# A change to a kernel

A Trainium2 kernel in Tile for eight cores. Each change is traced through the code before it is run; then its result is given, and at the end why.

## The inputs

From the reference program:

~~~python
kernel_name = 'mk_recurrent_d1_jaxref_r8_216fce'
_drawn_inputs = setup_float32
def setup_float32(seed: int=0):
    np.random.seed(seed)
    _w = jnp.asarray
    def _L0_attn_setup():
        import jax, jax.numpy as jnp
        import numpy as np
        B, T, C, H = (2, 256, 256, 16)
        HD = C // H
        BASE = 10000.0
        def _rope_tables(seq_len, d):
            p = jnp.arange(d // 2, dtype=jnp.float32)
            theta = jnp.power(BASE, -2.0 ** p / d)
            pos = jnp.arange(1, seq_len + 1, dtype=jnp.float32)[:, None]
            c = pos * theta
            ang = jnp.concatenate([c, c], axis=-1)
            return (jnp.cos(ang), jnp.sin(ang))
        def _rope(x):
            d = x.shape[-1]
            cos, sin = _rope_tables(x.shape[-2], d)
            half = d // 2
            x_rot = jnp.concatenate([-x[..., half:], x[..., :half]], axis=-1)
            return x * cos + x_rot * sin
        key = jax.random.key(0)
        k1, k2, k3 = jax.random.split(key, 3)
        x = jax.random.normal(k1, (B, T, C), dtype=jnp.float32)
        Wqkv = jax.random.normal(k2, (3 * C, C), dtype=jnp.float32) * 0.02
        bqkv = jnp.zeros((3 * C,), dtype=jnp.float32)
        Wo = jax.random.normal(k3, (C, C), dtype=jnp.float32) * 0.02
        bo = jnp.zeros((C,), dtype=jnp.float32)
        return {'x': x, 'Wqkv': Wqkv, 'bqkv': bqkv, 'Wo': Wo, 'bo': bo}
    _L0_attn_in = _L0_attn_setup()
    def _L0_ffn_setup():
        import math
        import jax, jax.numpy as jnp
        import numpy as np
        DIM = 256
        RANK = 8
        B, T = (4, 512)
        def _orthogonal(key, n):
            a = jax.random.normal(key, (n, n), dtype=jnp.float32)
            q, r = jnp.linalg.qr(a)
            q = q * jnp.sign(jnp.diagonal(r))[None, :]
            return q
        key = jax.random.key(0)
        kx, kf = jax.random.split(key)
        x = jax.random.normal(kx, (B, T, DIM), dtype=jnp.float32)
        fkeys = jax.random.split(kf, RANK)
        factors = jnp.stack([_orthogonal(fkeys[r], DIM) * (r + 1) ** (-0.5) for r in range(RANK)])
        bias = jnp.zeros((DIM,), dtype=jnp.float32)
        return {'x': x, 'factors': factors, 'bias': bias}
    _L0_ffn_in = _L0_ffn_setup()
    _d = {'L0_attn_x': _L0_attn_in['x'], 'L0_attn_Wqkv': _L0_attn_in['Wqkv'], 'L0_attn_bqkv': _L0_attn_in['bqkv'], 'L0_attn_Wo': _L0_attn_in['Wo'], 'L0_attn_bo': _L0_attn_in['bo'], 'L0_ffn_factors': _L0_ffn_in['factors'], 'L0_ffn_bias': _L0_ffn_in['bias']}
    _x0 = _d['L0_attn_x']
    _d['L0_attn_x'] = jax.random.normal(jax.random.fold_in(jax.random.key(0), 1), (4, 512, 256), dtype=_x0.dtype)
    del _x0
    return _d
def setup_float32(seed=0):
    import zlib
    import numpy as np
    out = dict(_drawn_inputs(seed))
    spreads = {'L0_attn_bqkv': (0.0, 0.754), 'L0_attn_bo': (0.0, 0.397), 'L0_ffn_bias': (0.0, 0.8)}
    factors = {'L0_attn_Wqkv': 8.0, 'L0_attn_Wo': 4.974}
    for name, (base, spread) in spreads.items():
        noise = np.random.default_rng([zlib.crc32(name.encode()), seed]).standard_normal(out[name].shape)
        drawn = base * np.exp(spread * noise) if base else spread * noise
        out[name] = jnp.asarray(drawn.astype(out[name].dtype))
    for name, factor in factors.items():
        out[name] = (out[name] * factor).astype(out[name].dtype)
    return out
def setup_inputs():
    return {k: jnp.asarray(v).astype(jnp.bfloat16) for k, v in setup_float32(0).items()}
~~~

## The kernel

This version passes the check below.

~~~python
import numpy as np
import ml_dtypes
import concourse.bass as bass
from concourse import mybir
from concourse.libnrt import PhysicalAddress, get_dma_mask_from_physical, logical_to_physical_core_id
F32 = mybir.dt.float32
BF = mybir.dt.bfloat16
F16 = mybir.dt.float16
AF = mybir.ActivationFunctionType
OP = mybir.AluOpType
AX = mybir.AxisListType
PSUM = bass.MemoryType.PSUM
POOL = mybir.EngineType.Pool
MROW = 22
def input_shard_spec():
    return {"L0_attn_x": (("core_a", "core_b"), None, None)}
def _consts():
    ident = np.eye(128)
    sel = np.zeros((128, 256))
    for h in range(8):
        base = (h // 4) * 128 + (h % 4) * 32
        for e in range(16):
            sel[h * 16 + e, base + e] = 1.0
        for d in range(8):
            sel[h * 16 + d + 8, base + 16 + d] = -1.0
            sel[h * 16 + d, base + 16 + d + 8] = 1.0
    for j in range(8):
        sel[:, 32 * j + MROW] = 0.0
    dup = np.zeros((128, 128))
    for a in range(128):
        for b in range(128):
            if a // 32 == b // 32 and a % 16 == b % 16 and a % 32 != MROW and b % 32 != MROW:
                dup[a, b] = 0.25
    neg = np.zeros((128, 4))
    neg[MROW::32, 2:] = -1.0
    p = np.arange(8, dtype=np.float32)
    theta = np.power(np.float32(10000.0), (-(np.float32(2.0) ** p) / np.float32(16))).astype(np.float32)
    pos = np.arange(1, 513, dtype=np.float32)[:, None]
    c = (pos * theta).astype(np.float32)
    ang = np.concatenate([c, c], axis=-1).astype(np.float64)
    tab = np.zeros((128, 512))
    for j in range(4):
        tab[32 * j:32 * j + 16] = np.cos(ang).T
        tab[32 * j + 16:32 * j + 32] = np.sin(ang).T
        tab[32 * j + MROW] = 1.0
    mains, tabs = [], []
    for par in range(2):
        row = np.concatenate([np.arange(par, 128, 2), np.arange(1 - par, 128, 2)])
        perm = np.zeros((128, 128))
        perm[row, np.arange(128)] = 1.0
        mask = np.where(row[None, :] > row[:, None], -1.0e30, 0.0)
        mains.append(np.concatenate([ident, sel, dup, mask, perm, neg], axis=1))
        tabs.append(tab.reshape(128, 4, 128)[:, :, row].reshape(128, 512))
    return np.stack(mains).astype(ml_dtypes.bfloat16), np.stack(tabs).astype(np.float16)
def _peer(arm, r):
    base = arm.logical - arm.logical % 8
    phys = logical_to_physical_core_id(base + r, arm.node_id_4)
    here = int(arm) % 128
    return (PhysicalAddress.from_phys(phys, node_id=arm.node_id_4), get_dma_mask_from_physical(here, phys),
            bin(get_dma_mask_from_physical(phys, here)).count("1"))
def kernel(tc, ins, outs):
    nc = tc.nc
    x = ins["L0_attn_x"]
    wqkv, bqkv = ins["L0_attn_Wqkv"], ins["L0_attn_bqkv"]
    wo, bo = ins["L0_attn_Wo"], ins["L0_attn_bo"]
    fac, fb = ins["L0_ffn_factors"], ins["L0_ffn_bias"]
    out = outs[0]
    main_np, tab_np = _consts()
    main_d = nc.inline_tensor(main_np, name="c_main")
    tab_d = nc.inline_tensor(tab_np, name="c_tab")
    hp_g = nc.gpsimd.partition_id() % 2
    hp_s = nc.sync.partition_id() % 2
    hp_a = nc.scalar.partition_id() % 2
    with tc.tile_pool(name="sb", bufs=1) as sb, \
            tc.tile_pool(name="p1", bufs=2, space=PSUM) as pp1, \
            tc.tile_pool(name="p2", bufs=3, space=PSUM) as pp2, \
            tc.tile_pool(name="pym", bufs=1, space=PSUM) as pym:
        xr = sb.tile([128, 4, 256], BF, name="xr")
        cm = sb.tile([128, 772], BF, name="cm")
        wr = sb.tile([128, 3, 256], BF, name="wr")
        bcol = sb.tile([128, 4], BF, name="bcol")
        tab = sb.tile([128, 512], F16, name="tab")
        fr = sb.tile([128, 2, 8, 256], BF, name="fr")
        wor = sb.tile([128, 2, 2, 128], BF, name="wor")
        fbr = sb.tile([128, 256], BF, name="fbr")
        bor = sb.tile([128, 256], BF, name="bor")
        xq = sb.tile([128, 2, 256], BF, name="xq")
        xv = x.rearrange("one (t p) c -> p (one t) c", p=128)
        nc.sync.dma_start(out=xr[:, 0:2], in_=xv[:, 0:2])
        nc.sync.dma_start(out=xr[:, 2:4], in_=xv[:, 2:4])
        nc.scalar.dma_start(out=cm[:], in_=main_d[bass.ds(hp_a, 1), :, :].rearrange("o p c -> p (o c)"))
        wv_ = wqkv.rearrange("(s two p) c -> p s two c", two=2, p=128)
        nc.sync.dma_start(out=wr[:], in_=wv_[:, :, bass.ds(hp_s, 1), :].rearrange("p s o c -> p s (o c)"))
        bv_ = bqkv.rearrange("(s two p) -> p s two", two=2, p=128)
        nc.scalar.dma_start(out=bcol[:, 0:3], in_=bv_[:, :, bass.ds(hp_a, 1)].rearrange("p s o -> p (s o)"), allow_slow_non_contiguous=True)
        nc.scalar.dma_start(out=tab[:], in_=tab_d[bass.ds(hp_a, 1), :, :].rearrange("o p c -> p (o c)"))
        fv = fac.rearrange("r (cc p) e -> p cc r e", p=128)
        for k in range(2):
            for cc in range(2):
                nc.sync.dma_start(out=fr[:, cc, 4 * k:4 * k + 4], in_=fv[:, cc, 4 * k:4 * k + 4])
        for cc in range(2):
            wo_ = wo.rearrange("(r p) (two c) -> p r two c", p=128, two=2)[:, :, bass.ds(hp_s if cc == 0 else 1 - hp_s, 1), :]
            nc.sync.dma_start(out=wor[:, :, cc, :], in_=wo_.rearrange("p r o c -> p r (o c)"))
        ident = cm[:, 0:128]
        sel = cm[:, 128:384]
        dup = cm[:, 384:512]
        mask = cm[:, 512:640]
        perm = cm[:, 640:768]
        neg = cm[:, 768:772]
        ones = sb.tile([128, 128], BF, name="ones")
        half = sb.tile([128, 128], BF, name="half")
        mxp = [[sb.tile([128, 128], BF, name=f"mxp{t}{g}") for g in range(2)] for t in range(4)]
        vt = sb.tile([128, 4, 8, 17], BF, name="vt")
        maskw = sb.tile([128, 512], BF, name="maskw")
        eps = sb.tile([128, 1], F32, name="eps")
        gat = {1: sb.tile([128, 8, 256], BF, name="gat1"), 3: sb.tile([128, 8, 256], BF, name="gat3"), 0: sb.tile([128, 8, 256], BF, name="gat0")}
        yr = {1: sb.tile([128, 64], BF, name="yr1"), 3: sb.tile([128, 128], BF, name="yr3"), 0: sb.tile([128, 64], BF, name="yr0")}
        yt = {1: sb.tile([128, 2, 64], BF, name="yt1"), 3: sb.tile([128, 2, 128], BF, name="yt3"), 0: sb.tile([128, 2, 64], BF, name="yt0")}
        nc.gpsimd.memset(vt[:, :, :, 16:17], 1.0)
        nc.gpsimd.memset(fbr[:], 0.0)
        nc.gpsimd.memset(bor[:], 0.0)
        nc.gpsimd.memset(ones[:], 1.0)
        nc.gpsimd.memset(half[:], 0.5)
        nc.gpsimd.memset(maskw[:, 0:384], 0.0)
        nc.gpsimd.tensor_copy(maskw[:, 384:512], mask)
        nc.gpsimd.dma_start(out=bcol[:, 3:4], in_=bqkv.rearrange("(s two p) -> p s two", two=2, p=128)[:, 2, bass.ds(1 - hp_g, 1)],
                            allow_slow_non_contiguous=True)
        for t2 in range(2):
            nc.gpsimd.dma_start(
                out=xq[64 * t2:64 * t2 + 64],
                in_=x.rearrange("one (tp t2 q hh) c -> t2 q (one tp) hh c", tp=2, t2=2, hh=2)[t2][:, :, bass.ds(hp_g, 1), :].rearrange("q a o c -> q a (o c)"))
        nc.gpsimd.dma_start(out=fbr[0:1, :], in_=fb[:].unsqueeze(0))
        nc.gpsimd.dma_start(out=bor[0:1, :], in_=bo[:].unsqueeze(0))
        for k in (1, 3, 0):
            nc.gpsimd.memset(gat[k][:].bitcast(F32), 0.0)
        def wrow(s, cc):
            return wr[:, s, cc * 128:(cc + 1) * 128]
        wqk = sb.tile([128, 2, 2, 256], BF, name="wqk")
        wv = sb.tile([128, 2, 128], BF, name="wv")
        wot = sb.tile([128, 2, 256], BF, name="wot")
        bpos = sb.tile([128, 4], F32, name="bpos")
        xn = sb.tile([128, 4, 256], BF, name="xn")
        st = sb.tile([128, 4, 6], F32, name="st")
        mv = sb.tile([128, 4, 2], F32, name="mv")
        rs = sb.tile([128, 4], F32, name="rs")
        xnt = sb.tile([128, 2, 512], BF, name="xnt")
        xno = sb.tile([128, 2, 2, 128], BF, name="xno")
        qs = sb.tile([128, 2, 512], BF, name="qs")
        ks = sb.tile([128, 2, 512], BF, name="ks")
        qd = sb.tile([128, 2, 512], BF, name="qd")
        fsum = sb.tile([128, 2, 256], BF, name="fsum")
        th = sb.tile([128, 2, 256], F32, name="th")
        hh = sb.tile([128, 2, 256], F32, name="hh")
        g2t = sb.tile([128, 2, 256], F32, name="g2t")
        xg = sb.tile([128, 2, 256], F32, name="xg")
        cb = sb.tile([128, 256], F32, name="cb")
        junk = [sb.tile([128, 512], BF, name=f"junk{i}") for i in range(4)]
        zer = sb.tile([128, 512], BF, name="zer")
        ym = pym.tile([128, 512], F32, name="ym")
        fps = ym[:].rearrange("p (a b) -> p a b", a=2)
        qp2 = ym[:, 136:392]
        def fill(n_):
            for _ in range(n_):
                nc.tensor.matmul(ym[:], zer[:, 0:128], zer[:], start=True, stop=True)
        def stat(t):
            nc.vector.bn_stats(st[:, t], xr[:, t])
        def aggr(t):
            nc.vector.bn_aggr(mv[:, t], st[:, t])
        def rstd(hf):
            hs = slice(2 * hf, 2 * hf + 2)
            nc.scalar.activation(rs[:, hs], mv[:, hs, 1], AF.Sqrt, bias=eps[:])
            nc.vector.reciprocal(rs[:, hs], rs[:, hs])
        def norm(t):
            nc.vector.tensor_scalar(xn[:, t], xr[:, t], mv[:, t, 0:1], rs[:, t:t + 1], OP.subtract, OP.mult)
        def xtr(hf):
            xp = pp2.tile([128, 2, 256], F32, tag="s2", name="xp")
            for t in range(2):
                for cc in range(2):
                    nc.tensor.matmul(xp[:, cc, t * 128:(t + 1) * 128], xn[:, 2 * hf + t, cc * 128:(cc + 1) * 128], perm, start=True, stop=True)
            nc.scalar.copy(xnt[:, :, 256 * hf:256 * hf + 256], xp[:])
        def proj(s, hf):
            c = slice(256 * hf, 256 * hf + 256)
            if hf == 0:
                pj = pp1.tile([128, 2, 512], F32, tag="s1", name="pj")
                pjs = [pj[:, g, 0:256] for g in range(2)]
            else:
                pjs = [pp2.tile([128, 256], F32, tag="s2", name="pj")[:] for g in range(2)]
            for g in range(2):
                for cc in range(2):
                    nc.tensor.matmul(pjs[g], wqk[:, s, cc, g * 128:(g + 1) * 128], xnt[:, cc, c],
                                     start=(cc == 0), stop=(cc == 1))
            return pjs
        def rope(s, hf, pjs):
            c = slice(256 * hf, 256 * hf + 256)
            dst = (qs, ks)[s]
            for g in range(2):
                nc.vector.scalar_tensor_tensor(dst[:, g, c], pjs[g], bpos[:, 2 * s + g:2 * s + g + 1], tab[:, c], OP.add, OP.mult)
        def double(hf):
            c = slice(256 * hf, 256 * hf + 256)
            qdp = pp2.tile([128, 2, 256], F32, tag="s2", name="qdp")
            for g in range(2):
                nc.tensor.matmul(qdp[:, g], dup, qs[:, g, c], start=True, stop=True)
            nc.scalar.copy(qd[:, :, c], qdp[:])
        def vproj(hf):
            vps = pp2.tile([128, 2, 128], F32, tag="s2", name="vps")
            for kl in range(2):
                kb = 2 * hf + kl
                for cc in range(2):
                    nc.tensor.matmul(vps[:, kl], xnt[:, cc, kb * 128:(kb + 1) * 128], wv[:, cc], start=(cc == 0), stop=(cc == 1))
            nc.scalar.copy(vt[:, 2 * hf:2 * hf + 2, :, 0:16], vps[:].rearrange("p k (h d) -> p k h d", h=8))
        def fadd(r0, r1):
            for r in range(r0, r1):
                nc.tensor.matmul(fps, ident, fr[:, :, r, :], start=(r == 0), stop=(r == 7))
            if r1 == 8:
                nc.scalar.mul(fsum[:], fps, float(1.0 / np.sqrt(8.0)))
        def gate1():
            for cc in range(2):
                nc.gpsimd.tensor_copy(xno[:, cc].rearrange("p tp (t2 q) -> p (tp t2) q", t2=2),
                                      xnt[:, cc].rearrange("p (t hh q) -> p t hh q", hh=2, q=64)[:, :, 0, :])
            hps = pp2.tile([128, 2, 256], F32, tag="s2", name="hps")
            for tp in range(2):
                for cc in range(2):
                    nc.tensor.matmul(hps[:, tp], xno[:, cc, tp], fsum[:, cc], start=(cc == 0), stop=False)
                nc.tensor.matmul(hps[:, tp], ones[:], fbr[:], start=False, stop=True)
            nc.scalar.activation(th[:], hps[:], AF.Tanh, scale=0.5)
            nc.scalar.copy(hh[:], hps[:])
            nc.gpsimd.tensor_tensor(th[:], th[:], hh[:], OP.mult)
            nc.gpsimd.tensor_tensor(g2t[:], th[:], hh[:], OP.add)
        def wotr():
            wps = pp2.tile([128, 2, 256], BF, tag="s2", name="wps")
            for cc in range(2):
                for rb in range(2):
                    nc.tensor.transpose(wps[:, cc, rb * 128:(rb + 1) * 128], wor[:, rb, cc], ident)
            nc.scalar.mul(wot[:], wps[:], 0.5)
        def gate2():
            cps = pp2.tile([128, 256], F32, tag="s2", name="cps")
            for cc in range(2):
                nc.tensor.matmul(cps[:], bcol[:, 2 + cc:3 + cc].to_broadcast([128, 128]), wot[:, cc], start=(cc == 0), stop=False)
            nc.tensor.matmul(cps[:], half[:], bor[:], start=False, stop=True)
            nc.scalar.copy(cb[:], cps[:])
            nc.gpsimd.tensor_tensor(xg[:], g2t[:], cb[:].unsqueeze(1).to_broadcast([128, 2, 256]), OP.mult)
            nc.gpsimd.tensor_tensor(xg[:], xg[:], xq[:], OP.add)
        units = [(1, (0, 1)), (2, (0,)), (2, (1,)), (3, (0,)), (3, (1,)), (0, (0, 1))]
        n = len(units)
        s1t, s2t, qd2, pts = {}, {}, {}, {}
        def S1(i, p):
            t, gs = units[i]
            nk = 128 * (t + 1)
            ps = pp1.tile([128, 2, 512], F32, tag="s1", name="s1")
            for gi, g in enumerate(gs):
                for j in (2 * p, 2 * p + 1):
                    r = slice(32 * j, 32 * j + 32)
                    s1t[i, g, j] = ps[:, j % 2, gi * nk:gi * nk + nk]
                    nc.tensor.matmul(s1t[i, g, j], qd[r, g, 128 * t:128 * t + 128], ks[r, g, 0:nk],
                                     start=True, stop=True)
        def red(i, p):
            t, gs = units[i]
            nk = 128 * (t + 1)
            for j in (2 * p, 2 * p + 1):
                for g in gs:
                    nc.vector.tensor_tensor_reduce(junk[j][:, 0:nk], s1t[i, g, j], maskw[:, 512 - nk:512], 1.0, -3.0e38, OP.add, OP.max,
                                                   mxp[t][g][:, 32 * j + MROW:32 * j + MROW + 1])
        def qmax(i):
            t, gs = units[i]
            ng = len(gs)
            for gi, g in enumerate(gs):
                o_ = qp2[:, gi * 128:gi * 128 + 128]
                nc.tensor.matmul(o_, dup, qs[:, g, 128 * t:128 * t + 128], start=True, stop=False)
                nc.tensor.matmul(o_, mxp[t][g][:], ident, start=False, stop=True)
            qd2[i] = sb.tile([128, ng, 128], BF, name=f"qd2{i}")
            nc.scalar.copy(qd2[i][:].rearrange("p g q -> p (g q)"), qp2[:, 0:128 * ng])
            pts[i] = sb.tile([128, 4, ng, 128 * (t + 1)], BF, name=f"pt{i}")
        def S2(i, js):
            t, gs = units[i]
            nk = 128 * (t + 1)
            for j in js:
                s2t[i, j] = pp2.tile([128, 512], F32, tag="s2", name="s2")
            for gi, g in enumerate(gs):
                for kb in range(t + 1):
                    for j in js:
                        r = slice(32 * j, 32 * j + 32)
                        c0 = gi * nk + 128 * kb
                        nc.tensor.matmul(s2t[i, j][:, c0:c0 + 128], ks[r, g, kb * 128:(kb + 1) * 128], qd2[i][r, gi, :],
                                         start=(gi == 0 and kb == 0), stop=True, skip_group_check=True)
            for j in js:
                for gi in range(len(gs)):
                    c0 = gi * nk + 128 * t
                    nc.tensor.matmul(s2t[i, j][:, c0:c0 + 128], mask, ident, start=False, stop=True, skip_group_check=True)
        def expo(i, j):
            t, gs = units[i]
            w = 128 * (t + 1) * len(gs)
            nc.scalar.activation(pts[i][:, j].rearrange("p g k -> p (g k)"), s2t[i, j][:, 0:w], AF.Exp)
        yv = ym[:, 0:136].rearrange("p (h d) -> p h d", h=8)
        def pv(i, j):
            t, gs = units[i]
            for gi, g in enumerate(gs):
                for kb in range(t + 1):
                    nc.tensor.matmul(yv[:, 4 * g + j, :], pts[i][:, j, gi, kb * 128:(kb + 1) * 128], vt[:, kb, 4 * g + j, :],
                                     start=(kb == 0), stop=(kb == t), skip_group_check=True)
        grp = {1: (1,), 2: (2, 3), 3: (2, 3), 0: (0,)}
        ybs = {}
        def fin1a(t):
            rl = sb.tile([128, 8], F32, name=f"rl{t}")
            nc.vector.reciprocal(rl[:], yv[:, :, 16])
            yb = ybs[t] = sb.tile([128, 8, 16], BF, name=f"yb{t}")
            nc.vector.tensor_tensor(yb[:], yv[:, :, 0:16], rl[:].unsqueeze(2).to_broadcast([128, 8, 16]), OP.mult)
        def fin1b(t):
            ytp = pp2.tile([128, 2, 64], F32, tag="s2", name="ytp")
            nc.tensor.matmul(ytp[:].rearrange("p a b -> p (a b)"), ybs[t][:].rearrange("p h d -> p (h d)"), ident, start=True, stop=True)
            k = grp[t][-1]
            c0 = 64 * grp[t].index(t)
            nc.scalar.copy(yt[k][:, :, c0:c0 + 64], ytp[:])
        def exch(k, cc_):
            for arm in tc.SwitchCoreId([POOL], n=128):
                me = arm.logical % 8
                to, dmask, n_in = _peer(arm, me ^ 1)
                cc_.remote_dma(yr[k][:], yt[k][:, 1, :], remote_sem=cc_.sems[k], pid=to.pnc, routing_id=to.rid, dma_engine_mask=dmask)
                cc_.wait_inc(cc_.sems[k], n_in, acquire=[yr[k][:]])
        spss, tmps = {}, {}
        def rows(k):
            return slice(0, 128) if k == 3 else slice(64, 128) if k == 1 else slice(0, 64)
        def fin2a(k):
            pr = rows(k)
            sps = spss[k] = pp2.tile([128, 256], F32, tag="s2", name="sps")
            nc.tensor.matmul(sps[pr], yt[k][:, 0, :], wot[:, 0], start=True, stop=False)
            nc.tensor.matmul(sps[pr], yr[k][:], wot[:, 1], start=False, stop=True)
        def fin2b(k):
            pr, tp = rows(k), k // 2
            tmp = sb.tile([128, 256], F32, name=f"tmp{k}")
            nc.vector.tensor_tensor(tmp[pr], spss[k][pr], g2t[pr, tp], OP.mult)
            (nc.vector if k == 0 else nc.gpsimd).tensor_tensor(gat[k][pr, 0, :], tmp[pr], xg[pr, tp], OP.add)
        def gather(k, cc_):
            pr = rows(k)
            for arm in tc.SwitchCoreId([POOL], n=128):
                me = arm.logical % 8
                to, dmask, _ = _peer(arm, 0)
                if me == 0:
                    cc_.wait_inc(cc_.sems[4 + k], sum(_peer(arm, r)[2] for r in range(1, 8)), acquire=[gat[k][:]])
                else:
                    cc_.remote_dma(gat[k][pr, me, :], gat[k][pr, 0, :], remote_sem=cc_.sems[4 + k], pid=to.pnc, routing_id=to.rid,
                                   dma_engine_mask=dmask)
            ov = out.rearrange("b (t q hh) c -> t q b hh c", t=4, hh=2)
            for i_, t in enumerate(grp[k]):
                q = slice(64 * (t % 2), 64 * (t % 2) + 64)
                nc.sync.dma_start(out=ov[t], in_=gat[k][q].rearrange("p (b hh) c -> p b hh c", hh=2))
        ENG = mybir.EngineType
        with tc.collective(replica_groups=[list(range(8))], shared_outs=[gt[:] for gt in gat.values()] + [yy[:] for yy in yr.values()], sems=8) as cc_, \
                tc.manual_schedule(engines={ENG.PE, ENG.Activation, ENG.DVE}):
            nc.scalar.preload_act_table(AF.Sqrt)
            nc.vector.memset(zer[:], 0.0)
            nc.vector.memset(eps[:], 1e-5)
            for t in (1, 2, 3, 0):
                for g in range(2):
                    nc.vector.memset(mxp[t][g][:], 0.0)
            fill(9)
            stat(0)
            stat(1)
            aggr(0)
            aggr(1)
            nc.scalar.activation(rs[:, 0:2], mv[:, 0:2, 1], AF.Sqrt, bias=eps[:])
            stat(2)
            nc.vector.reciprocal(rs[:, 0:2], rs[:, 0:2])
            norm(0)
            norm(1)
            xtr(0)
            fill(2)
            stat(3)
            aggr(2)
            aggr(3)
            nc.scalar.activation(rs[:, 2:4], mv[:, 2:4, 1], AF.Sqrt, bias=eps[:])
            pw = [pp2.tile([128, 2, 256], F32, tag="s2", name="pw") for _ in range(2)]
            for s in range(2):
                for cc in range(2):
                    nc.tensor.matmul(pw[s][:, cc], wrow(s, cc), sel, start=True, stop=True)
                nc.scalar.copy(wqk[:, s], pw[s][:])
            bps = pp1.tile([128, 4], F32, tag="s1", name="bps")
            for s in range(2):
                for g in range(2):
                    nc.tensor.matmul(bps[:, 2 * s + g:2 * s + g + 1], sel[:, g * 128:(g + 1) * 128],
                                     bcol[:, s:s + 1], start=True, stop=True)
            nc.vector.reciprocal(rs[:, 2:4], rs[:, 2:4])
            norm(2)
            norm(3)
            nc.vector.tensor_tensor(bpos[:], bps[:], neg, OP.add)
            pj = proj(0, 0)
            rope(0, 0, pj)
            pj = proj(1, 0)
            rope(1, 0, pj)
            xtr(1)
            pvw = pp2.tile([128, 2, 128], BF, tag="s2", name="pvw")
            for cc in range(2):
                nc.tensor.transpose(pvw[:, cc], wrow(2, cc), ident)
            nc.scalar.copy(wv[:], pvw[:])
            double(0)
            pj = proj(0, 1)
            rope(0, 1, pj)
            S1(0, 0)
            red(0, 0)
            S1(0, 1)
            red(0, 1)
            nc.scalar.preload_act_table(AF.Exp)
            fadd(0, 4)
            pj = proj(1, 1)
            rope(1, 1, pj)
            vproj(0)
            double(1)
            S1(1, 0)
            red(1, 0)
            vproj(1)
            fadd(4, 8)
            ends = {0: 1, 2: 2, 4: 3, 5: 0}
            for i in range(n):
                qmax(i)
                if i > 0:
                    expo(i - 1, 3)
                if i < n - 1:
                    S1(i + 1, 1)
                    red(i + 1, 1)
                S2(i, [0, 1, 2])
                expo(i, 0)
                expo(i, 1)
                expo(i, 2)
                if i > 0:
                    pv(i - 1, 3)
                    if i - 1 in ends:
                        fin1a(ends[i - 1])
                S2(i, [3])
                if i + 2 < n:
                    S1(i + 2, 0)
                    red(i + 2, 0)
                for j in range(3):
                    pv(i, j)
                if i == 0:
                    wotr()
                    gate1()
                if i == 1:
                    gate2()
                if i - 1 in ends:
                    fin1b(ends[i - 1])
                    if ends[i - 1] in gat:
                        exch(ends[i - 1], cc_)
                if i - 2 in ends and ends[i - 2] in gat:
                    k = ends[i - 2]
                    fin2a(k)
                    fin2b(k)
                    gather(k, cc_)
            expo(n - 1, 3)
            pv(n - 1, 3)
            fin1a(0)
            fin1b(0)
            exch(0, cc_)
            fin2a(3)
            fin2b(3)
            gather(3, cc_)
            fin2a(0)
            fin2b(0)
            gather(0, cc_)
~~~

## The check

Each version is built for the chip and then run in the instruction-level simulator with its race detector on. The run must end, and the outputs must be finite and agree with the reference within bounds. A version can fail by a data race, a semaphore race, a deadlock, NaN or inf, wrong values, a read of memory that it has not written, or a refusal by the build. The simulator fills memory that was never written with NaN and refuses most reads of bytes that still belong to an earlier tile. Tile gives a tile its slot at its first write; tiles of one tag take their slots in the order in which the code first writes them, while other ready work may be reordered; a deadlock over slots is found when the kernel is built. The race detector takes semaphore waits and drains, with what follows from them, as order. Queue order serves between TensorE's matmuls and transposes, except in the row-tile case below; on another engine it does not order a compute instruction's write after an earlier compute instruction's read, whatever the distance. It also counts as data races, when nothing orders them, two engines on one PSUM bank and 32-partition quadrant, reads included; two matmuls from different row tiles of one tiling mode into one bank and quadrant; and two Pool instructions in which different Q7 cores both read or both write the same 16 partitions, the cores being counted from each operand's start partition. A wait on an engine's compute instruction covers its earlier compute instructions. Most reads of SBUF or PSUM bytes last written under another tensor's name are refused, padding included.

## Change 1, to the kernel above

~~~diff
--- before.py
+++ after.py
@@ -85,22 +85,6 @@
         fbr = sb.tile([128, 256], BF, name="fbr")
         bor = sb.tile([128, 256], BF, name="bor")
         xq = sb.tile([128, 2, 256], BF, name="xq")
-        xv = x.rearrange("one (t p) c -> p (one t) c", p=128)
-        nc.sync.dma_start(out=xr[:, 0:2], in_=xv[:, 0:2])
-        nc.sync.dma_start(out=xr[:, 2:4], in_=xv[:, 2:4])
-        nc.scalar.dma_start(out=cm[:], in_=main_d[bass.ds(hp_a, 1), :, :].rearrange("o p c -> p (o c)"))
-        wv_ = wqkv.rearrange("(s two p) c -> p s two c", two=2, p=128)
-        nc.sync.dma_start(out=wr[:], in_=wv_[:, :, bass.ds(hp_s, 1), :].rearrange("p s o c -> p s (o c)"))
-        bv_ = bqkv.rearrange("(s two p) -> p s two", two=2, p=128)
-        nc.scalar.dma_start(out=bcol[:, 0:3], in_=bv_[:, :, bass.ds(hp_a, 1)].rearrange("p s o -> p (s o)"), allow_slow_non_contiguous=True)
-        nc.scalar.dma_start(out=tab[:], in_=tab_d[bass.ds(hp_a, 1), :, :].rearrange("o p c -> p (o c)"))
-        fv = fac.rearrange("r (cc p) e -> p cc r e", p=128)
-        for k in range(2):
-            for cc in range(2):
-                nc.sync.dma_start(out=fr[:, cc, 4 * k:4 * k + 4], in_=fv[:, cc, 4 * k:4 * k + 4])
-        for cc in range(2):
-            wo_ = wo.rearrange("(r p) (two c) -> p r two c", p=128, two=2)[:, :, bass.ds(hp_s if cc == 0 else 1 - hp_s, 1), :]
-            nc.sync.dma_start(out=wor[:, :, cc, :], in_=wo_.rearrange("p r o c -> p r (o c)"))
         ident = cm[:, 0:128]
         sel = cm[:, 128:384]
         dup = cm[:, 384:512]
@@ -109,13 +93,13 @@
         neg = cm[:, 768:772]
         ones = sb.tile([128, 128], BF, name="ones")
         half = sb.tile([128, 128], BF, name="half")
-        mxp = [[sb.tile([128, 128], BF, name=f"mxp{t}{g}") for g in range(2)] for t in range(4)]
+        mxp = [sb.tile([128, 2, 128], BF, name=f"mxp{t}") for t in range(4)]
         vt = sb.tile([128, 4, 8, 17], BF, name="vt")
         maskw = sb.tile([128, 512], BF, name="maskw")
         eps = sb.tile([128, 1], F32, name="eps")
-        gat = {1: sb.tile([128, 8, 256], BF, name="gat1"), 3: sb.tile([128, 8, 256], BF, name="gat3"), 0: sb.tile([128, 8, 256], BF, name="gat0")}
-        yr = {1: sb.tile([128, 64], BF, name="yr1"), 3: sb.tile([128, 128], BF, name="yr3"), 0: sb.tile([128, 64], BF, name="yr0")}
-        yt = {1: sb.tile([128, 2, 64], BF, name="yt1"), 3: sb.tile([128, 2, 128], BF, name="yt3"), 0: sb.tile([128, 2, 64], BF, name="yt0")}
+        gat = {t: sb.tile([128, 8, 256], BF, name=f"gat{t}") for t in (1, 2, 3, 0)}
+        yr = {t: sb.tile([128, 64], BF, name=f"yr{t}") for t in (1, 2, 3, 0)}
+        yt = {t: sb.tile([128, 2, 64], BF, name=f"yt{t}") for t in (1, 2, 3, 0)}
         nc.gpsimd.memset(vt[:, :, :, 16:17], 1.0)
         nc.gpsimd.memset(fbr[:], 0.0)
         nc.gpsimd.memset(bor[:], 0.0)
@@ -131,8 +115,9 @@
                 in_=x.rearrange("one (tp t2 q hh) c -> t2 q (one tp) hh c", tp=2, t2=2, hh=2)[t2][:, :, bass.ds(hp_g, 1), :].rearrange("q a o c -> q a (o c)"))
         nc.gpsimd.dma_start(out=fbr[0:1, :], in_=fb[:].unsqueeze(0))
         nc.gpsimd.dma_start(out=bor[0:1, :], in_=bo[:].unsqueeze(0))
-        for k in (1, 3, 0):
-            nc.gpsimd.memset(gat[k][:].bitcast(F32), 0.0)
+        for t in (1, 2, 3, 0):
+            pr = slice(64 * (t % 2), 64 * (t % 2) + 64)
+            nc.gpsimd.memset(gat[t][pr].bitcast(F32), 0.0)
         def wrow(s, cc):
             return wr[:, s, cc * 128:(cc + 1) * 128]
         wqk = sb.tile([128, 2, 2, 256], BF, name="wqk")
@@ -157,7 +142,6 @@
         junk = [sb.tile([128, 512], BF, name=f"junk{i}") for i in range(4)]
         zer = sb.tile([128, 512], BF, name="zer")
         ym = pym.tile([128, 512], F32, name="ym")
-        fps = ym[:].rearrange("p (a b) -> p a b", a=2)
         qp2 = ym[:, 136:392]
         def fill(n_):
             for _ in range(n_):
@@ -195,6 +179,12 @@
             dst = (qs, ks)[s]
             for g in range(2):
                 nc.vector.scalar_tensor_tensor(dst[:, g, c], pjs[g], bpos[:, 2 * s + g:2 * s + g + 1], tab[:, c], OP.add, OP.mult)
+        def rope1(s, pjs):
+            dst = (qs, ks)[s]
+            for g in range(2):
+                qf = sb.tile([128, 256], F32, name=f"qf{s}{g}")
+                nc.scalar.activation(qf[:], pjs[g], AF.Identity, bias=bpos[:, 2 * s + g:2 * s + g + 1])
+                nc.gpsimd.tensor_tensor(dst[:, g, 256:512], qf[:], tab[:, 256:512], OP.mult)
         def double(hf):
             c = slice(256 * hf, 256 * hf + 256)
             qdp = pp2.tile([128, 2, 256], F32, tag="s2", name="qdp")
@@ -208,11 +198,11 @@
                 for cc in range(2):
                     nc.tensor.matmul(vps[:, kl], xnt[:, cc, kb * 128:(kb + 1) * 128], wv[:, cc], start=(cc == 0), stop=(cc == 1))
             nc.scalar.copy(vt[:, 2 * hf:2 * hf + 2, :, 0:16], vps[:].rearrange("p k (h d) -> p k h d", h=8))
-        def fadd(r0, r1):
-            for r in range(r0, r1):
-                nc.tensor.matmul(fps, ident, fr[:, :, r, :], start=(r == 0), stop=(r == 7))
-            if r1 == 8:
-                nc.scalar.mul(fsum[:], fps, float(1.0 / np.sqrt(8.0)))
+        def fadd():
+            fps = pp2.tile([128, 2, 256], F32, tag="s2", name="fps")
+            for r in range(8):
+                nc.tensor.matmul(fps[:], ident, fr[:, :, r, :], start=(r == 0), stop=(r == 7))
+            return fps
         def gate1():
             for cc in range(2):
                 nc.gpsimd.tensor_copy(xno[:, cc].rearrange("p tp (t2 q) -> p (tp t2) q", t2=2),
@@ -246,27 +236,36 @@
         def S1(i, p):
             t, gs = units[i]
             nk = 128 * (t + 1)
-            ps = pp1.tile([128, 2, 512], F32, tag="s1", name="s1")
+            ps = s1t[i, p] = pp1.tile([128, 2, 512], F32, tag="s1", name="s1")
             for gi, g in enumerate(gs):
                 for j in (2 * p, 2 * p + 1):
                     r = slice(32 * j, 32 * j + 32)
-                    s1t[i, g, j] = ps[:, j % 2, gi * nk:gi * nk + nk]
-                    nc.tensor.matmul(s1t[i, g, j], qd[r, g, 128 * t:128 * t + 128], ks[r, g, 0:nk],
-                                     start=True, stop=True)
+                    nc.tensor.matmul(ps[:, j % 2, gi * nk:gi * nk + nk], qd[r, g, 128 * t:128 * t + 128], ks[r, g, 0:nk],
+                                     start=(gi == 0), stop=True, skip_group_check=True)
+        def M1(i, p):
+            t, gs = units[i]
+            if len(gs) == 2:
+                for jl in range(2):
+                    for gi in range(2):
+                        c0 = 128 * (t + 1) * gi + 128 * t
+                        nc.tensor.matmul(s1t[i, p][:, jl, c0:c0 + 128], ident, mask, start=False, stop=True, skip_group_check=True)
         def red(i, p):
             t, gs = units[i]
             nk = 128 * (t + 1)
-            for j in (2 * p, 2 * p + 1):
-                for g in gs:
-                    nc.vector.tensor_tensor_reduce(junk[j][:, 0:nk], s1t[i, g, j], maskw[:, 512 - nk:512], 1.0, -3.0e38, OP.add, OP.max,
-                                                   mxp[t][g][:, 32 * j + MROW:32 * j + MROW + 1])
+            if len(gs) == 2:
+                mo = mxp[t][:].rearrange("p g (j e) -> p j g e", e=32)[:, 2 * p:2 * p + 2, :, MROW]
+                nc.vector.tensor_reduce(mo, s1t[i, p][:, :, 0:2 * nk].rearrange("p j (g k) -> p j g k", g=2), AX.X, OP.max)
+            else:
+                for j in (2 * p, 2 * p + 1):
+                    nc.vector.tensor_tensor_reduce(junk[j][:, 0:nk], s1t[i, p][:, j % 2, 0:nk], maskw[:, 512 - nk:512], 1.0, -3.0e38,
+                                                   OP.add, OP.max, mxp[t][:, gs[0], 32 * j + MROW:32 * j + MROW + 1])
         def qmax(i):
             t, gs = units[i]
             ng = len(gs)
             for gi, g in enumerate(gs):
                 o_ = qp2[:, gi * 128:gi * 128 + 128]
                 nc.tensor.matmul(o_, dup, qs[:, g, 128 * t:128 * t + 128], start=True, stop=False)
-                nc.tensor.matmul(o_, mxp[t][g][:], ident, start=False, stop=True)
+                nc.tensor.matmul(o_, mxp[t][:, g], ident, start=False, stop=True)
             qd2[i] = sb.tile([128, ng, 128], BF, name=f"qd2{i}")
             nc.scalar.copy(qd2[i][:].rearrange("p g q -> p (g q)"), qp2[:, 0:128 * ng])
             pts[i] = sb.tile([128, 4, ng, 128 * (t + 1)], BF, name=f"pt{i}")
@@ -282,6 +281,9 @@
                         c0 = gi * nk + 128 * kb
                         nc.tensor.matmul(s2t[i, j][:, c0:c0 + 128], ks[r, g, kb * 128:(kb + 1) * 128], qd2[i][r, gi, :],
                                          start=(gi == 0 and kb == 0), stop=True, skip_group_check=True)
+        def M2(i, js):
+            t, gs = units[i]
+            nk = 128 * (t + 1)
             for j in js:
                 for gi in range(len(gs)):
                     c0 = gi * nk + 128 * t
@@ -297,7 +299,6 @@
                 for kb in range(t + 1):
                     nc.tensor.matmul(yv[:, 4 * g + j, :], pts[i][:, j, gi, kb * 128:(kb + 1) * 128], vt[:, kb, 4 * g + j, :],
                                      start=(kb == 0), stop=(kb == t), skip_group_check=True)
-        grp = {1: (1,), 2: (2, 3), 3: (2, 3), 0: (0,)}
         ybs = {}
         def fin1a(t):
             rl = sb.tile([128, 8], F32, name=f"rl{t}")
@@ -307,9 +308,7 @@
         def fin1b(t):
             ytp = pp2.tile([128, 2, 64], F32, tag="s2", name="ytp")
             nc.tensor.matmul(ytp[:].rearrange("p a b -> p (a b)"), ybs[t][:].rearrange("p h d -> p (h d)"), ident, start=True, stop=True)
-            k = grp[t][-1]
-            c0 = 64 * grp[t].index(t)
-            nc.scalar.copy(yt[k][:, :, c0:c0 + 64], ytp[:])
+            nc.scalar.copy(yt[t][:], ytp[:])
         def exch(k, cc_):
             for arm in tc.SwitchCoreId([POOL], n=128):
                 me = arm.logical % 8
@@ -318,7 +317,7 @@
                 cc_.wait_inc(cc_.sems[k], n_in, acquire=[yr[k][:]])
         spss, tmps = {}, {}
         def rows(k):
-            return slice(0, 128) if k == 3 else slice(64, 128) if k == 1 else slice(0, 64)
+            return slice(64 * (k % 2), 64 * (k % 2) + 64)
         def fin2a(k):
             pr = rows(k)
             sps = spss[k] = pp2.tile([128, 256], F32, tag="s2", name="sps")
@@ -327,8 +326,13 @@
         def fin2b(k):
             pr, tp = rows(k), k // 2
             tmp = sb.tile([128, 256], F32, name=f"tmp{k}")
-            nc.vector.tensor_tensor(tmp[pr], spss[k][pr], g2t[pr, tp], OP.mult)
-            (nc.vector if k == 0 else nc.gpsimd).tensor_tensor(gat[k][pr, 0, :], tmp[pr], xg[pr, tp], OP.add)
+            if k in (1, 2):
+                nc.scalar.copy(tmp[pr], spss[k][pr])
+                nc.gpsimd.tensor_tensor(tmp[pr], tmp[pr], g2t[pr, tp], OP.mult)
+                nc.gpsimd.tensor_tensor(gat[k][pr, 0, :], tmp[pr], xg[pr, tp], OP.add)
+            else:
+                nc.vector.tensor_tensor(tmp[pr], spss[k][pr], g2t[pr, tp], OP.mult)
+                nc.vector.tensor_tensor(gat[k][pr, 0, :], tmp[pr], xg[pr, tp], OP.add)
         def gather(k, cc_):
             pr = rows(k)
             for arm in tc.SwitchCoreId([POOL], n=128):
@@ -340,19 +344,32 @@
                     cc_.remote_dma(gat[k][pr, me, :], gat[k][pr, 0, :], remote_sem=cc_.sems[4 + k], pid=to.pnc, routing_id=to.rid,
                                    dma_engine_mask=dmask)
             ov = out.rearrange("b (t q hh) c -> t q b hh c", t=4, hh=2)
-            for i_, t in enumerate(grp[k]):
-                q = slice(64 * (t % 2), 64 * (t % 2) + 64)
-                nc.sync.dma_start(out=ov[t], in_=gat[k][q].rearrange("p (b hh) c -> p b hh c", hh=2))
+            nc.sync.dma_start(out=ov[k], in_=gat[k][pr].rearrange("p (b hh) c -> p b hh c", hh=2))
         ENG = mybir.EngineType
         with tc.collective(replica_groups=[list(range(8))], shared_outs=[gt[:] for gt in gat.values()] + [yy[:] for yy in yr.values()], sems=8) as cc_, \
                 tc.manual_schedule(engines={ENG.PE, ENG.Activation, ENG.DVE}):
+            xv = x.rearrange("one (t p) c -> p (one t) c", p=128)
+            nc.sync.dma_start(out=xr[:, 0:2], in_=xv[:, 0:2])
+            nc.sync.dma_start(out=xr[:, 2:4], in_=xv[:, 2:4])
             nc.scalar.preload_act_table(AF.Sqrt)
+            nc.scalar.dma_start(out=cm[:], in_=main_d[bass.ds(hp_a, 1), :, :].rearrange("o p c -> p (o c)"))
+            wv_ = wqkv.rearrange("(s two p) c -> p s two c", two=2, p=128)
+            nc.sync.dma_start(out=wr[:], in_=wv_[:, :, bass.ds(hp_s, 1), :].rearrange("p s o c -> p s (o c)"))
+            bv_ = bqkv.rearrange("(s two p) -> p s two", two=2, p=128)
+            nc.scalar.dma_start(out=bcol[:, 0:3], in_=bv_[:, :, bass.ds(hp_a, 1)].rearrange("p s o -> p (s o)"), allow_slow_non_contiguous=True)
+            nc.scalar.dma_start(out=tab[:], in_=tab_d[bass.ds(hp_a, 1), :, :].rearrange("o p c -> p (o c)"))
+            fv = fac.rearrange("r (cc p) e -> p cc r e", p=128)
+            for k in range(2):
+                for cc in range(2):
+                    nc.sync.dma_start(out=fr[:, cc, 4 * k:4 * k + 4], in_=fv[:, cc, 4 * k:4 * k + 4])
+            for cc in range(2):
+                wo_ = wo.rearrange("(r p) (two c) -> p r two c", p=128, two=2)[:, :, bass.ds(hp_s if cc == 0 else 1 - hp_s, 1), :]
+                nc.sync.dma_start(out=wor[:, :, cc, :], in_=wo_.rearrange("p r o c -> p r (o c)"))
             nc.vector.memset(zer[:], 0.0)
             nc.vector.memset(eps[:], 1e-5)
             for t in (1, 2, 3, 0):
-                for g in range(2):
-                    nc.vector.memset(mxp[t][g][:], 0.0)
-            fill(9)
+                nc.vector.memset(mxp[t][:], 0.0)
+            fill(8)
             stat(0)
             stat(1)
             aggr(0)
@@ -363,7 +380,7 @@
             norm(0)
             norm(1)
             xtr(0)
-            fill(2)
+            fill(1)
             stat(3)
             aggr(2)
             aggr(3)
@@ -372,8 +389,10 @@
             for s in range(2):
                 for cc in range(2):
                     nc.tensor.matmul(pw[s][:, cc], wrow(s, cc), sel, start=True, stop=True)
-                nc.scalar.copy(wqk[:, s], pw[s][:])
-            bps = pp1.tile([128, 4], F32, tag="s1", name="bps")
+            nc.scalar.copy(wqk[:, 0], pw[0][:])
+            nc.scalar.preload_act_table(AF.Exp)
+            nc.vector.tensor_copy(wqk[:, 1], pw[1][:])
+            bps = ym[:, 400:404]
             for s in range(2):
                 for g in range(2):
                     nc.tensor.matmul(bps[:, 2 * s + g:2 * s + g + 1], sel[:, g * 128:(g + 1) * 128],
@@ -381,42 +400,46 @@
             nc.vector.reciprocal(rs[:, 2:4], rs[:, 2:4])
             norm(2)
             norm(3)
-            nc.vector.tensor_tensor(bpos[:], bps[:], neg, OP.add)
+            nc.vector.tensor_tensor(bpos[:], bps, neg, OP.add)
             pj = proj(0, 0)
             rope(0, 0, pj)
+            xtr(1)
             pj = proj(1, 0)
             rope(1, 0, pj)
-            xtr(1)
             pvw = pp2.tile([128, 2, 128], BF, tag="s2", name="pvw")
             for cc in range(2):
                 nc.tensor.transpose(pvw[:, cc], wrow(2, cc), ident)
             nc.scalar.copy(wv[:], pvw[:])
             double(0)
             pj = proj(0, 1)
-            rope(0, 1, pj)
+            rope1(0, pj)
+            vproj(0)
+            pj = proj(1, 1)
+            rope1(1, pj)
             S1(0, 0)
+            S1(0, 1)
+            M1(0, 0)
             red(0, 0)
-            S1(0, 1)
+            M1(0, 1)
             red(0, 1)
-            nc.scalar.preload_act_table(AF.Exp)
-            fadd(0, 4)
-            pj = proj(1, 1)
-            rope(1, 1, pj)
-            vproj(0)
+            fps = fadd()
             double(1)
             S1(1, 0)
             red(1, 0)
-            vproj(1)
-            fadd(4, 8)
             ends = {0: 1, 2: 2, 4: 3, 5: 0}
             for i in range(n):
                 qmax(i)
+                if i == 0:
+                    nc.scalar.mul(fsum[:], fps[:], float(1.0 / np.sqrt(8.0)))
                 if i > 0:
                     expo(i - 1, 3)
-                if i < n - 1:
+                if i + 1 < n:
                     S1(i + 1, 1)
+                S2(i, [0, 1, 2])
+                if i + 1 < n:
+                    M1(i + 1, 1)
                     red(i + 1, 1)
-                S2(i, [0, 1, 2])
+                M2(i, [0, 1, 2])
                 expo(i, 0)
                 expo(i, 1)
                 expo(i, 2)
@@ -427,19 +450,22 @@
                 S2(i, [3])
                 if i + 2 < n:
                     S1(i + 2, 0)
+                M2(i, [3])
+                if i + 2 < n:
+                    M1(i + 2, 0)
                     red(i + 2, 0)
                 for j in range(3):
                     pv(i, j)
                 if i == 0:
+                    vproj(1)
                     wotr()
                     gate1()
                 if i == 1:
                     gate2()
                 if i - 1 in ends:
                     fin1b(ends[i - 1])
-                    if ends[i - 1] in gat:
-                        exch(ends[i - 1], cc_)
-                if i - 2 in ends and ends[i - 2] in gat:
+                    exch(ends[i - 1], cc_)
+                if i - 2 in ends:
                     k = ends[i - 2]
                     fin2a(k)
                     fin2b(k)
@@ -447,9 +473,9 @@
             expo(n - 1, 3)
             pv(n - 1, 3)
             fin1a(0)
+            fin2a(3)
             fin1b(0)
             exch(0, cc_)
-            fin2a(3)
             fin2b(3)
             gather(3, cc_)
             fin2a(0)
~~~

### Trace

1. Hunks in the diff's order.
- Hunk 1 deletes the loads of xr, cm, wr, bcol[:, 0:3], tab, fr and wor from the head of the kernel.
- Hunk 2 turns mxp into four tiles [128, 2, 128], and gat, yr and yt into one tile per t in (1, 2, 3, 0).
- Hunk 3 zeroes only 64 rows of each gat on Pool.
- Hunk 4 drops the fps view of ym.
- Hunk 5 adds rope1: ScalarE into qf, then Pool into qs or ks.
- Hunk 6 gives fadd a slot of tag "s2".
- Hunk 7 makes S1 use one start per bank, adds M1, and adds a tensor_reduce form of red.
- Hunk 8 splits the mask matmuls out of S2 as M2.
- Hunks 9 to 12 make exchange, fin1b, fin2b and gather work per t.
- Hunk 13 puts the deleted loads back inside the collective and manual_schedule block, and fill becomes 8.
- The later hunks move bps to ym[:, 400:404], move preload_act_table(AF.Exp), and reorder proj, rope, vproj, M1, M2, fadd and fin2a(3).

2. Moved loads: does any line between the old and the new place read one of the loaded tiles? The old place follows the tile xq; the new one follows `with tc.collective(...)`, near the end of the text. Between them stand mostly function definitions, which run only when called later. The lines that execute there are the slices of cm, the Pool memsets, the Pool DMAs and the gat memsets. The slices `ident = cm[:, 0:128]` to `neg = cm[:, 768:772]` are views and access nothing.

3. The Pool lines one at a time. `nc.gpsimd.memset(vt...)`, fbr, bor, ones, half and `maskw[:, 0:384]` write constants only. The next line, untouched by the diff because it lies between hunk 2 and hunk 3, is `nc.gpsimd.tensor_copy(maskw[:, 384:512], mask)`. Its input is `mask = cm[:, 512:640]`. That is a real read of 128 columns of cm, on all 128 partitions.

4. Who writes cm before it? The only write of cm in the whole kernel is `nc.scalar.dma_start(out=cm[:], in_=main_d[...])`. Hunk 1 deletes it above this copy, and hunk 13 adds it below, after `nc.scalar.preload_act_table(AF.Sqrt)`. In traced order the copy now comes first and the load second.

5. Can scheduling repair that order? Dependencies are recorded as instructions are traced, so a read followed by a write becomes write after read: the load would have to wait for the copy, not the copy for the load. Reordering of ready work keeps such an edge. Tile also gives cm its slot at its first write, and that write is the later load, so at the copy cm has neither data nor an address of its own. No line shown fills it earlier. The copy therefore reads a tile that was never written.

6. Does the value matter? `maskw[:, 512 - nk:512]` still feeds red in the one-group branch, units 1 to 4. For unit 1, nk = 384 and the slice 128:512 includes the copied 384:512. So the copy is not dead, and an unwritten mask would reach the maxima in mxp[2]. The refusal comes sooner, at the read itself.

7. Other tiles of the moved loads. `bcol[:, 3:4]` is a Pool DMA write, disjoint from columns 0:3. xq, fbr and bor are filled from DRAM and not from moved tiles. xr, wr, tab, fr and wor are first used after the new loads: stat(0), the pw matmuls, rope, fadd and wotr respectively. Only cm is read early.

8. S1 and M1, unit 0 with t = 1, nk = 256. For j = 0 the bank ps[:, 0] gets g0 at 0:256 with start=True and g1 at 256:512 with start=False. The first matmul clears the bits of the bank, so the second overwrites clear columns; the Trainium skill's PSUM page states that first_mm clears the whole bank's bits over the written quadrants. M1 adds ident.T @ mask = mask[q, k] at 128:256 and 384:512, both already written, so it accumulates. Each bank gets a single row tile j in S1. For unit 5, nk = 128, the blocks are 0:128 and 128:256, again the diagonals. These values close.

9. The new red form has input [128, 2, 2, nk] and output mxp viewed as p j g at column 32j + 22. For p = 1, j runs over 2 and 3. Each maximum lands where qmax reads `mxp[t][:, g]`. The output is bf16, but the operation is a maximum and adds nothing up. The argument order of tensor_reduce is not printed anywhere, so it stays open.

10. rope1: pjs in PSUM is read by ScalarE, qf is SBUF, and Pool multiplies qf by tab into SBUF. No Pool operand lies in PSUM, and (x + b) * tab equals the earlier expression.

11. bps at ym columns 400:404 and qp2 at 136:392 do not overlap. The fill matmuls precede bps, and its DVE read into bpos precedes the first qmax in traced order. Each fresh start in ym clears bits, but the bps columns are each a single matmul.

12. Half-row memsets of gat: gat[1][64:128] starts at partition 64, so core 0 serves 64 to 79 there, whereas in `memset(half[:])` core 4 serves them. Whether every such pair is ordered depends on waits that Tile emits, which are not printed. This is a possible race, not a shown one.

13. Weighing. The copy of mask before the only load of cm holds on every schedule and is met at the very first Pool work, ahead of the Pool memsets of step 12 and of anything numeric. The forecast is a read of cm that nothing has written, reported as such; NaN in the outputs would be the same fault seen later.

Verdict before the run: it reads memory that it has not written, or goes out of bounds (chance of passing: 3 in 100).

### Result

The version read memory that it had not written, or went out of bounds.

~~~text
concourse.bass_interp.WorkerFailure: Worker process crashed during simulation: 1 (exit code 1), 2 (exit code 1), 3 (exit code 1), 4 (exit code 1), 5 (exit code 1), 6 (exit code 1), 7 (exit code 1), 8 (exit code 1)
Worker 1 raised RuntimeError: Attempt to read data for sbuf tensor cm_113 (id: 7) accessed memory that's uninitialized
(The other workers' errors are in this exception's `raised`, and on stderr.)
~~~

## Trying a fix

Steps 3 to 5 of the trace found this fault: the message's tensor cm_113 is the tile cm, read by `nc.gpsimd.tensor_copy(maskw[:, 384:512], mask)` before its only load, which hunk 13 placed later. All eight workers stop there. The copy has to follow that load.

~~~diff
--- before.py
+++ after.py
@@ -107,5 +107,4 @@
         nc.gpsimd.memset(half[:], 0.5)
         nc.gpsimd.memset(maskw[:, 0:384], 0.0)
-        nc.gpsimd.tensor_copy(maskw[:, 384:512], mask)
         nc.gpsimd.dma_start(out=bcol[:, 3:4], in_=bqkv.rearrange("(s two p) -> p s two", two=2, p=128)[:, 2, bass.ds(1 - hp_g, 1)],
                             allow_slow_non_contiguous=True)
@@ -354,4 +353,5 @@
             nc.scalar.preload_act_table(AF.Sqrt)
             nc.scalar.dma_start(out=cm[:], in_=main_d[bass.ds(hp_a, 1), :, :].rearrange("o p c -> p (o c)"))
+            nc.gpsimd.tensor_copy(maskw[:, 384:512], mask)
             wv_ = wqkv.rearrange("(s two p) c -> p s two c", two=2, p=128)
             nc.sync.dma_start(out=wr[:], in_=wv_[:, :, bass.ds(hp_s, 1), :].rearrange("p s o c -> p s (o c)"))
~~~

The copy is now traced after the load of cm, so it waits for that DMA, and red(1, 0), the first reader of maskw, is traced later still. No tile or byte is added. The first run had been built, so slots are likely sound. The open risk is a race the early stop hid: the memsets of gat[1] and gat[3] start at partition 64 and use other Q7 cores there than the full-height memsets. Chance of passing: 66 in 100.

The patched version passed the check.

The run confirms that tracing the copy after the load of cm cures the fault; the patched version was not run on a chip. It adds only the order that the copy needs, and gives up no part of the change. Moving only the load of cm back above the copy should do too (not run), at the cost of that part of the move. "All eight workers stop there" goes beyond the message, which lists eight crashes but prints only Worker 1's error.

## Why change 1 failed

Tile derives dependencies from trace order: a read traced before the only write gets no edge from it, and the later load has to wait for the read. In the passing kernel the load stood above the copy, which gave read-after-write.

A chip would not refuse the read. It would copy whatever those bytes held into the mask that `red` adds for units 1 to 4 (not run).

The trace in hindsight. The forecast was right. Steps 3 to 5 decided it. The message does not bear out step 5's "nor an address of its own": the read is reported under cm's own name.

Step 1 is false in "Hunks 9 to 12 make exchange, fin1b, fin2b and gather work per t": no hunk changes a line of exch, and the store in gather, now to `ov[k]`, changes in hunk 13. Step 2's list of the lines that execute between the two places is incomplete: it leaves out the Pool copy that step 3 finds. Step 13 is false in "at the very first Pool work, ahead of the Pool memsets of step 12": six Pool memsets, from vt to `maskw[:, 0:384]`, are written before the copy, the one of half among them; only the gat memsets follow.

The patched version passed, so the doubts of steps 9 and 12 did not fail the check.

To carry over. When loads are moved to a later place in a Tile kernel, look through all lines that execute between the old and the new place, the unchanged ones too, for every read or other write of the loaded bytes, also through view names such as `mask`.
